# A change to a kernel

A Trainium2 kernel in Tile. Each change is traced through the code before it is run; then its result is given, and at the end why.

## The inputs

From the reference program:

~~~python
kernel_name = 'mk_adaln_ffn_d1_seqx_r2_fff9f0'
~~~

The reference program's inputs, by name, type and shape:

~~~text
x: float32 [4, 1024, 512]
cond_256: float32 [4, 128]
L0_cond_q_right: float32 [4, 128]
L0_cond_spectral_gate: float32 [1, 1, 1, 128]
L0_ffn_gate_w: float32 [8, 512]
L0_ffn_fc1_w: float32 [8, 2048, 512]
L0_ffn_fc1_b: float32 [8, 1, 2048]
L0_ffn_fc2_w: float32 [8, 2048, 512]
L0_ffn_fc2_b: float32 [8, 1, 512]
~~~

## The kernel

This version passes the check below. Parts that the changes do not touch are left out, as marked.

~~~python
from contextlib import ExitStack
import concourse.bass as bass
import concourse.tile as tile
from concourse import mybir
from concourse.ap import dram_disjoint_views
from concourse.masks import make_identity, make_upper_triangular
from concourse._compat import with_exitstack
F32 = mybir.dt.float32
BF16 = mybir.dt.bfloat16
F16 = mybir.dt.float16
I32 = mybir.dt.int32
AF = mybir.ActivationFunctionType
ALU = mybir.AluOpType
AX = mybir.AxisListType
PSUM = bass.MemoryType.PSUM
P = 128
D = 512
NJ = 4
E = 8
K = 2
H = 2048
N = 4096
NT = N // P
CAP = K * (N // E)
NS = E * CAP // P
HALF = 512
PER = HALF // P
NG = 4
HG = H // NG
HB = HG // 2
NHC = H // P
DB = D // 2
EPS = 1e-8
CW = 32
QT = P // CW
SIGN_L = ((1, -1, -1, -1), (1, 1, -1, 1), (1, 1, 1, -1), (1, -1, 1, 1))
SIGN_R = ((1, 1, 1, 1), (-1, 1, -1, 1), (-1, 1, 1, -1), (-1, -1, 1, 1))
# ... lines 38 to 50 left out
):
    nc = tc.nc
    V = nc.vector
    const = ctx.enter_context(tc.tile_pool(name="const", bufs=1))
    wpool = ctx.enter_context(tc.tile_pool(name="wpool", bufs=2))
    wsum = ctx.enter_context(tc.tile_pool(name="wsum", bufs=1))
    dram = ctx.enter_context(tc.tile_pool(name="dram", bufs=1, space=bass.MemoryType.DRAM))
    choice = dram.tile([N, 4], F32, name="choice")
    q_sb = const.tile([P, 33 + NJ * E], F32, name="q_sb")
    gw_sb = q_sb[:, 33:].rearrange("p (i e) -> p i e", e=E)
    b1_sb = const.tile([P, E, NHC], F32, name="b1_sb")
    nc.sync.dma_start(q_sb, small)
    nc.scalar.dma_start(b1_sb, b1)
    ident = const.tile([P, P], F32, name="ident")
    picked = const.tile([P, NT, 4], F32, name="picked")
    M = const.tile([P, NJ, NJ], F32, name="M")
    slot_tok = const.tile([P, NS], I32, name="slot_tok")
    slot_add = const.tile([P, NS], I32, name="slot_add")
    slot_cho = const.tile([P, NS], I32, name="slot_cho")
    def load_w1(k):
        e, g = divmod(k, NG)
        w = wpool.tile([P, 2, 2, 2, HB], F32, tag="w1", name=f"w1_{k}")
        nc.sync.dma_start(w, w1[e, g])
        return w
    def load_w2(k):
        e, g = divmod(k, NG)
        w = wpool.tile([P, 2, 2, D], F32, tag="w2", name=f"w2_{k}")
        nc.sync.dma_start(
            w, w2[e, g * HG : (g + 1) * HG, :].rearrange("(a c p) d -> p a c d", p=P, c=2)
        )
        return w
    def sums(pool, tag, k, shape, b11, b12, b21, b22, minus=False):
        t = [pool.tile(shape, F32, tag=f"{tag}{i}", name=f"{tag}{i}_{k}") for i in range(4)]
        G = nc.gpsimd
        steps = [
            lambda: G.tensor_tensor(t[0], b12, b11, ALU.subtract),
            lambda: G.tensor_tensor(t[1], b22, t[0], ALU.subtract),
            lambda: G.tensor_tensor(t[2], *((b12, b22) if minus else (b22, b12)), ALU.subtract),
            lambda: G.tensor_tensor(t[3], b21, t[1], ALU.subtract),
        ]
        return [b11, b21, b22, t[3], t[0], t[1], t[2]], steps
    def left1(k, w):
        s = [wsum.tile([P, 2, HB], F32, tag=f"s{i}", name=f"s{i}_{k}") for i in range(4)]
        G = nc.gpsimd
        steps = [
            lambda: G.tensor_tensor(s[0], w[:, 1, 0], w[:, 1, 1], ALU.add),
            lambda: G.tensor_tensor(s[1], s[0], w[:, 0, 0], ALU.subtract),
            lambda: G.tensor_tensor(s[2], w[:, 0, 0], w[:, 1, 0], ALU.subtract),
            lambda: G.tensor_tensor(s[3], w[:, 0, 1], s[1], ALU.subtract),
        ]
        return [w[:, 0, 0], w[:, 0, 1], s[3], w[:, 1, 1], s[0], s[1], s[2]], steps
    HS = HALF // 2
    def left_sub(k, n, block, tag=None):
        G = nc.gpsimd
        t = wsum.tile([P, 4, P], F32, tag=f"sub{tag or n}", name=f"sub{n}_{k}")
        def b(m, c):
            return block[:, c, m * P : (m + 1) * P]
        steps = [
            lambda: G.tensor_tensor(t[:, 0], b(1, 0), b(1, 1), ALU.add),
            lambda: G.tensor_tensor(t[:, 1], t[:, 0], b(0, 0), ALU.subtract),
            lambda: G.tensor_tensor(t[:, 2], b(0, 0), b(1, 0), ALU.subtract),
            lambda: G.tensor_tensor(t[:, 3], b(0, 1), t[:, 1], ALU.subtract),
        ]
        return [b(0, 0), b(0, 1), t[:, 3], b(1, 1), t[:, 0], t[:, 1], t[:, 2]], steps
    def right_sub(pool, e, n, block):
        t = pool.tile([P, 4, HS], F32, tag=f"xsub{n}", name=f"xsub{n}_{e}")
        def b(c, h):
            return block[:, c, h * HS : (h + 1) * HS]
        steps = [
            lambda: V.tensor_tensor(t[:, 0], b(0, 1), b(0, 0), ALU.subtract),
            lambda: V.tensor_tensor(t[:, 1], b(1, 1), t[:, 0], ALU.subtract),
            lambda: V.tensor_tensor(t[:, 2], b(1, 1), b(0, 1), ALU.subtract),
            lambda: V.tensor_tensor(t[:, 3], b(1, 0), t[:, 1], ALU.subtract),
        ]
        return [b(0, 0), b(1, 0), b(1, 1), t[:, 3], t[:, 0], t[:, 1], t[:, 2]], steps
    def right2(k, w):
        return sums(
            wsum,
            "t",
            k,
            [P, 2, DB],
            w[:, 0, :, :DB],
            w[:, 0, :, DB:],
            w[:, 1, :, :DB],
            w[:, 1, :, DB:],
            minus=True,
        )
    KE = K * E
    TG = 16
    GROUPS = NT // TG
    TC = 8
    BIG = 1.5 * 2.0**23
    PT = CAP // P
    WIDE = 40.0
    with ExitStack() as rctx:
        rctx.enter_context(tc.manual_schedule())
        rp = rctx.enter_context(tc.tile_pool(name="rp", bufs=1))
        xp = rctx.enter_context(tc.tile_pool(name="xp", bufs=GROUPS * NJ))
        gp = rctx.enter_context(tc.tile_pool(name="gp", bufs=2))
        oh = rctx.enter_context(tc.tile_pool(name="oh", bufs=2))
        rps = rctx.enter_context(tc.tile_pool(name="rps", bufs=2, space=PSUM))
        tps = rctx.enter_context(tc.tile_pool(name="tps", bufs=1, space=PSUM))
        def bank(pool, tag, n=""):
            return pool.tile([P, 512], F32, tag=tag, name=f"{tag}{n}")
        xb = {}
        for g in range(GROUPS):
            for j in range(NJ):
                xb[g, j] = xp.tile([P, QT, TG * CW], F32, tag="xb", name=f"xb{g}_{j}")
                nc.sync.dma_start(xb[g, j], xt[g, j])
        w1_next, w2_next = load_w1(0), load_w2(0)
        sign = rp.tile([P, 2, NJ, NJ], F32, name="sign")
# ... lines 162 to 167 left out
        eps = rp.tile([P, 1], F32, name="eps")
        V.memset(eps, EPS)
        PK = 2
        Gw = rp.tile([P, PK, NJ, CW], F32, name="Gw")
        V.memset(Gw, 0.0)
        make_identity(nc, ident)
        upper = rp.tile([P, P], BF16, name="upper")
        make_upper_triangular(nc, upper, 1.0, diag=False)
        ones = rp.tile([P, P], BF16, name="ones")
        nc.gpsimd.memset(ones, 1.0)
        def iota(shape, pattern, base, mult, name):
            i = rp.tile(shape, I32, name=name + "_i")
            nc.gpsimd.iota(i, pattern=pattern, base=base, channel_multiplier=mult)
            return i
        MID = N // 2
        TILES = [P, E, PT]
# ... lines 184 to 195 left out
        SUM = 4
        PAD = TG - SUM
        cnt = [
            [rp.tile([P, PAD + TG + 1, KE], BF16, name=f"cnt{g}_{i}") for i in range(3)]
# ... lines 200 to 205 left out
        ss = rp.tile([P, 2], F32, name="ss")
        sq = rp.tile([P, 2, NJ], F32, name="sq")
        for s in range(2):
            nc.scalar.activation(sq[:, s], q4[:, s, 0, :], AF.Square, accum_out=ss[:, s : s + 1])
        rt = rp.tile([P, 2], F32, name="rt")
        nc.scalar.activation(rt, ss, AF.Sqrt, bias=eps)
        LR = rp.tile([P, 2, NJ, NJ], F32, name="LR")
        V.tensor_tensor(LR, q4, sign, ALU.mult)
        CUBE = [P, NJ, NJ, NJ]
        prod = rp.tile(CUBE, F32, name="prod")
# ... lines 216 to 222 left out
        GC = [P, NJ, E, NJ]
        gprod = rp.tile(GC, F32, name="gprod")
# ... lines 225 to 230 left out
        G = rp.tile([P, NJ, E], F32, name="G")
        V.tensor_reduce(G, gprod, AX.X, ALU.add)
        rr = rp.tile([P, 2], F32, name="rr")
        V.reciprocal(rr, rt)
        rt2 = rp.tile([P, 2], F32, name="rt2")
# ... lines 236 to 238 left out
        norm = rp.tile([P, 1], F32, name="norm")
# ... lines 240 to 243 left out
        rev = rp.tile([P, E], F32, name="rev")
        V.tensor_copy(rev, rev_i)
        mid = (P - 1) / 2
        lane = rp.tile([P, P, TC, K], F16, name="lane")
        tile_no = rp.tile([P, E, PT, TC, K], F16, name="tile_no")
        for k in range(K):
            lane_f = rp.tile([P, P], F32, name=f"lane_f{k}")
# ... lines 251 to 258 left out
            tile_f = rp.tile(TILES, F32, name=f"tile_f{k}")
# ... lines 260 to 266 left out
        tok_f = rp.tile([P, NT], F32, name="tok_f")
        V.tensor_copy(tok_f, tok_i)
        tok_no = rp.tile([P, NT, K], F16, name="tok_no")
        V.tensor_copy(tok_no, tok_f.unsqueeze(2).to_broadcast([P, NT, K]))
        place = rp.tile([P, PT], F32, name="place")
# ... lines 272 to 275 left out
        second = rp.tile([P, NT], F32, name="second")
        rank_first = rp.tile([P, NT, K], F32, name="rank_first")
        tok_ps = bank(tps, "tok_ps")[:, : K * NS].rearrange("p (k s) -> p k s", k=K)
        BK = TG // PK
# ... lines 280 to 293 left out
        def turned(g):
            t = gp.tile([P, BK, CW], F32, tag="lt", name=f"lts{g}")
            V.transpose(t.rearrange("p t w -> p (t w)"), lt_ps[g])
            lg[g] = t[:, :, : PK * E].rearrange("p b (s e) -> p s b e", s=PK)
        def choose(g):
            ts = slice(g * TG, (g + 1) * TG)
            mask = cnt[g][0][:, PAD : PAD + TG].rearrange("p t (k e) -> p t k e", k=K)
            def over_e(a):
                return a.unsqueeze(2).to_broadcast(T8)
            mx = gp.tile([P, TG], F32, tag="mx", name=f"mx{g}")
            V.tensor_reduce(mx.rearrange("p (s b) -> p s b", s=PK), lg[g], AX.X, ALU.max)
            d = gp.tile(T8, F32, tag="d", name=f"d{g}")
# ... lines 306 to 313 left out
            ex = gp.tile(T8, F32, tag="ex", name=f"ex{g}")
            nc.scalar.activation(ex, d, AF.Exp)
            q = gp.tile(T8, F32, tag="q", name=f"q{g}")
            V.scalar_tensor_tensor(q, d, 0.0, revb, ALU.is_equal, ALU.mult)
            for k in range(K):
# ... lines 319 to 321 left out
                if k == 0:
                    V.scalar_tensor_tensor(ex, mask[:, :, 0, :], -2.0, ex, ALU.mult, ALU.add)
                    V.tensor_reduce(second[:, ts], ex, AX.X, ALU.max)
                    q = gp.tile(T8, F32, tag="q", name=f"q1{g}")
# ... lines 326 to 352 left out
        def places(g):
            each = [P, TG, K]
            r = gp.tile([P, TG, KE], F32, tag="r", name=f"r{g}")
# ... lines 356 to 358 left out
            loc = gp.tile(each, F32, tag="loc", name=f"loc{g}")
            V.tensor_reduce(loc, r.rearrange("p t (k e) -> p t k e", k=K), AX.X, ALU.add)
            h = gp.tile(each, F32, tag="h", name=f"h{g}")
            V.tensor_scalar(h, loc, 1.0 / P, BIG, ALU.mult, ALU.add)
            V.tensor_scalar(h, h, BIG, None, ALU.subtract)
            lo = gp.tile(each, F16, tag="lo", name=f"lo{g}")
            hi = gp.tile(each, F16, tag="hi", name=f"hi{g}")
# ... lines 366 to 370 left out
        A, W = {}, {}
        def one_hots(g, c, hi, lo, parts=1, by_tile=True):
# ... lines 373 to 377 left out
            B = oh.tile(of_tile, F16, tag="B", name=f"B{g}_{c}")
            W[g, c] = oh.tile(of_tile, F16, tag="W", name=f"W{g}_{c}")
            A[g, c] = oh.tile([P, P, TC * K], F16, tag="A", name=f"A{g}_{c}")
# ... lines 381 to 399 left out
        def tokens(g, c):
            for t in range(TC):
                for k in range(K):
                    nc.tensor.matmul(
                        tok_ps[:, k, :],
                        lhsT=A[g, c][:, :, t * K + k],
                        rhs=W[g, c][:, :, t * K + k],
                        start=g == 0 and c == 0 and t == 0 and k == 0,
                        stop=g == GROUPS - 1 and c == TG // TC - 1 and t == TC - 1,
                        skip_group_check=True,
                    )
        last = GROUPS - 1
# ... lines 412 to 426 left out
        total = rp.tile([P, KE], F32, name="total")
# ... lines 428 to 431 left out
        SE = [P, E, PT]
        placed = place.unsqueeze(1).to_broadcast(SE)
        left = [rp.tile(SE, F32, name=f"left{k}") for k in range(K)]
        has = rp.tile([P, K, E, PT], F32, name="has")
        any_ = rp.tile(SE, F32, name="any")
        has0 = has[:, 0]
        def of_e(k):
            return total[:, k * E : (k + 1) * E].unsqueeze(2).to_broadcast(SE)
        Q = nc.gpsimd
        Q.tensor_tensor(left[0], of_e(0), placed, ALU.subtract)
        Q.tensor_scalar(has0, left[0], 0.5, None, ALU.is_ge)
        Q.tensor_scalar(has[:, 1], has0, -1.0, 1.0, ALU.mult, ALU.add)
# ... lines 444 to 453 left out
        tok = rp.tile([P, K, NS], F32, name="tok")
        V.tensor_tensor(tok, tok_ps, has.rearrange("p k e s -> p k (e s)"), ALU.mult)
        tokf = rp.tile([P, NS], F32, name="tokf")
# ... lines 457 to 459 left out
        den = rp.tile([P, NT], F32, name="den")
# ... lines 461 to 464 left out
        t = rp.tile([P, NS], F32, name="t")
        V.tensor_scalar(t, tokf, -(P - 1) / 2, 1.0 / P, ALU.add, ALU.mult)
        V.tensor_scalar(t, t, BIG, None, ALU.add)
        V.tensor_scalar(t, t, BIG, None, ALU.subtract)
        u = rp.tile([P, NS], F32, name="u")
        V.scalar_tensor_tensor(u, t, -float(P), tokf, ALU.mult, ALU.add)
        V.scalar_tensor_tensor(u, u, float(NT), t, ALU.mult, ALU.add)
        V.tensor_copy(slot_cho, u)
    hp = ctx.enter_context(tc.tile_pool(name="hp", bufs=1))
    xdp = ctx.enter_context(tc.tile_pool(name="xdp", bufs=2))
    xtp = ctx.enter_context(tc.tile_pool(name="xtp", bufs=1))
    xgp = ctx.enter_context(tc.tile_pool(name="xgp", bufs=1))
    op = ctx.enter_context(tc.tile_pool(name="op", bufs=1))
    ap = ctx.enter_context(tc.tile_pool(name="ap", bufs=1))
    sp = ctx.enter_context(tc.tile_pool(name="sp", bufs=2))
    ps_x = ctx.enter_context(tc.tile_pool(name="ps_x", bufs=1, space=PSUM))
    ps_1 = ctx.enter_context(tc.tile_pool(name="ps_1", bufs=4, space=PSUM))
    ps_2 = ctx.enter_context(tc.tile_pool(name="ps_2", bufs=3, space=PSUM))
    SLOTS = CAP // P
    LEFT, RIGHT = slice(0, DB), slice(DB, D)
    STORED = (0, 1, 4, 5, 2, 3, 6, 7)
    NK = E * NG
    LAG = 2
    slots_of = [xgp.tile([P, PER, D], F32, name=f"rows{half}") for half in range(2)]
    def gather(e, st, src, at):
        t = slots_of[at // PER][:, at % PER]
        s = e * SLOTS + st
        nc.gpsimd.indirect_dma_start(
            out=t,
            out_offset=None,
            in_=src,
            in_offset=bass.IndirectOffsetOnAxis(ap=slot_tok[:, s : s + 1], axis=0),
        )
        return t
    def bank1(name):
        return ps_1.tile([P, HALF], F32, tag="p1", name=name)
    beside = [hp.tile([P, 4, 2, HALF], F32, name=f"beside{i}") for i in range(2)]
    unused = [hp.tile([P, 2, HALF], F32, name=f"hidden{i}") for i in range(3)]
    stored, turned_of = {}, {}
    out_of = dram_disjoint_views(out, SLOTS)
    class Rows:
        def __init__(self, e):
            self.e = e
            self.c = sp.tile([P, SLOTS, 4], F32, tag="c", name=f"c_{e}")
            self.w = sp.tile([P, SLOTS], F32, tag="w", name=f"w_{e}")
            self.rows = [None] * SLOTS
        def gather_choice(self, st):
            s = self.e * SLOTS + st
            nc.gpsimd.indirect_dma_start(
                out=self.c[:, st, :],
                out_offset=None,
                in_=choice,
                in_offset=bass.IndirectOffsetOnAxis(ap=slot_cho[:, s : s + 1], axis=0),
            )
        def gather_rows(self, st):
            assert self.e == E - 1 or STORED.index(st) in turned_of[self.e + 1]
            self.rows[st] = gather(self.e, st, out, STORED.index(st))
        def weights(self):
            mine = sp.tile([P, SLOTS, K], F32, tag="mine", name=f"mine_{self.e}")
            V.tensor_scalar(mine, self.c[:, :, K:], float(E - self.e), None, ALU.is_equal)
            V.tensor_tensor(mine, mine, self.c[:, :, :K], ALU.mult)
            V.tensor_reduce(self.w, mine, AX.X, ALU.add)
        def weigh(self, st, acc, columns=slice(0, D)):
            r = self.rows[st][:, columns]
            V.scalar_tensor_tensor(r, acc, self.w[:, st : st + 1], r, ALU.mult, ALU.add)
        def scatter(self, st):
            s = self.e * SLOTS + st
            stored.setdefault(self.e, set()).add(st)
            nc.gpsimd.indirect_dma_start(
                out=out_of[st],
                out_offset=bass.IndirectOffsetOnAxis(ap=slot_add[:, s : s + 1], axis=0),
                in_=self.rows[st],
                in_offset=None,
                bounds_check=N - 1,
                oob_is_err=False,
            )
        def store(self, st, acc):
            if self.e == E - 1:
                self.weigh(st, acc)
                self.scatter(st)
                return
            nc.scalar.activation(acc, acc, AF.Copy, scale=self.w[:, st : st + 1])
            r = self.rows[st]
            nc.gpsimd.tensor_tensor(r, acc, r, ALU.add)
            self.scatter(st)
    class Slots:
        def __init__(self, e):
            self.e = e
            self.a = xdp.tile([P, NJ, HALF], F32, tag="xa", name=f"xa_{e}")
            self.c = xtp.tile([P, 2, HALF], F32, tag="xc", name=f"xc_{e}")
            self.b = xdp.tile([P, 2, HALF], F32, tag="xb", name=f"xb_{e}")
            self.rotated = 0
        def gather(self, half):
            for st in range(half * PER, (half + 1) * PER):
                gather(self.e, st, x, st)
        def gather_ahead(self, t, half, st):
            s = self.e * SLOTS + half * PER + st
            nc.gpsimd.indirect_dma_start(
                out=t,
                out_offset=None,
                in_=xq,
                in_offset=bass.IndirectOffsetOnAxis(ap=slot_tok[:, s : s + 1], axis=0),
            )
        def exchange(self, t, half, at, b):
            assert self.e == 1 or all(
                STORED[half * PER + st] in stored[self.e - 2] for st in range(at, at + t.shape[1])
            )
            for q in range(QT):
                nc.sync.dma_start(
                    slots_of[half][
                        q * CW : (q + 1) * CW, at : at + t.shape[1], b * P : (b + 1) * P
                    ],
                    t[b * CW : (b + 1) * CW, :, q * P : (q + 1) * P],
                )
        def arrive(self, half, part):
            n = PER if half == 0 else 2
            t = self.a if half == 0 else self.b
            at = part // 2 * n
            if part % 2 == 0:
                return [
                    lambda st=st: self.gather_ahead(t[:, st], half, at + st) for st in range(n)
                ]
            return [lambda b=b: self.exchange(t, half, at, b) for b in range(QT)]
        def turn_squares(self, half, j, t):
            V.transpose(
                t.rearrange("p (a w) -> p a w", w=CW),
                slots_of[half].rearrange("p s (q j w) -> p j (s q) w", q=QT, j=NJ)[:, j],
            )
            if j == NJ - 1:
                for st in range(PER):
                    turned_of.setdefault(self.e, set()).add(half * PER + st)
        def steps(self, half):
            bank = {}
            def squares(j):
                bank[j] = self.bank(half, j, ps_x, "xps")
                self.turn_squares(half, j, bank[j])
            for j in range(NJ):
                yield lambda j=j: squares(j)
                if j == 0:
                    yield lambda: [self.add(half, i, 0, bank[0]) for i in range(2)]
                    yield lambda: [self.add(half, i, 0, bank[0]) for i in range(2, NJ)]
                    continue
                for i in range(NJ):
                    yield lambda i=i, j=j: self.add(half, i, j, bank[j])
        def of(self, half, i):
            return self.a[:, i] if half == 0 else (self.c[:, i] if i < 2 else self.b[:, i - 2])
        def bank(self, half, j, pool, tag):
            return pool.tile([P, HALF], F32, tag=tag, name=f"xps_{self.e}_{half}_{j}")
        def transpose(self, half, j, st, t):
            nc.tensor.transpose(
                t[:, st * P : (st + 1) * P], slots_of[half][:, st, j * P : (j + 1) * P], ident
            )
        def add(self, half, i, j, t):
            self.rotated += i == NJ - 1
            self.weighted(self.of(half, i), i, j, t)
        def weighted(self, to, i, j, t):
            if j == 0:
                nc.scalar.activation(to, t, AF.Copy, scale=M[:, i, 0:1])
            else:
                V.scalar_tensor_tensor(to, t, M[:, i, j : j + 1], to, ALU.mult, ALU.add)
        def factors(self):
            return sums(
                xtp,
                "x",
                self.e,
                [P, 2, HALF],
                self.a[:, :2],
                self.c,
                self.a[:, 2:],
                self.b,
            )
    now = [0, 0]
    background = []
    fetches = []
    def turn(n=1):
        for _ in range(n):
            if background:
                background.pop(0)()
        if fetches:
            fetches.pop(0)()
    def product2(out, st0, factors, n, first, tiles=range(2)):
        for m in tiles:
            for c in range(2):
                nc.tensor.matmul(
                    out[m] if isinstance(out, list) else out[:, m],
                    lhsT=factors[0][n][:, c, (st0 + m) * P : (st0 + m + 1) * P],
                    rhs=factors[1][n][:, c, :],
                    start=first and c == 0 and (m == 0 or isinstance(out, list)),
                    stop=c == 1,
                    skip_group_check=True,
                )
        if st0 + 2 == PER and 1 in tiles and n in (2, 4, 5):
            unused.append(factors[0][n])
            if n == 2 and waiting:
                background.insert(0, waiting.pop())
    waiting = []
    def chain(k):
        h11, h22, h21, r12 = (beside[k % 2][:, i] for i in range(4))
        s1, s2 = unused.pop(0), unused.pop(0)
        hidden[k] = [h11, h21, None, h22, s1, s2, r12]
        def last():
            hidden[k][2] = s4 = unused.pop(0)
            V.tensor_tensor(s4, h21, s2, ALU.subtract)
        background[:0] = [
            lambda: V.scalar_tensor_tensor(s1, r12, 0.0, h22, ALU.max, ALU.add),
            lambda: V.tensor_tensor(s2, s1, h11, ALU.subtract),
            lambda: V.scalar_tensor_tensor(r12, r12, 0.0, h11, ALU.max, ALU.subtract),
        ]
        (waiting if k else background).append(last)
    hidden = {}
    def relu(h):
        nc.scalar.activation(h, h, AF.Relu)
    def within(out, subs, n, i, first=False):
        nc.tensor.matmul(
            out,
            lhsT=subs[0][n][i],
            rhs=subs[1][n][i],
            start=first,
            stop=True,
            skip_group_check=True,
        )
    def layer1(k, factors, subs):
        e, g = divmod(k, NG)
        lo, hi = (b1_sb[:, e, g * 4 + 2 * a : g * 4 + 2 * a + 2] for a in range(2))
        h = beside[k % 2]
        h11, h22, h21, r12 = (h[:, i] for i in range(4))
        A, B = slice(0, HS), slice(HS, HALF)
        a = [bank1(f"a{m}_{k}") for m in range(2)]
        def half(out, m, n, first):
            for c in range(2):
                nc.tensor.matmul(
                    out,
                    lhsT=factors[0][n][:, c, m * P : (m + 1) * P],
                    rhs=factors[1][n][:, c, :],
                    start=first and c == 0,
                    stop=c == 1,
                    skip_group_check=True,
                )
        for m in range(2):
            half(a[m], m, 0, True)
            nc.scalar.activation(h11[:, m], a[m], AF.Identity, bias=lo[:, m : m + 1])
            if m == 1:
                nc.scalar.activation(r12[:, m], a[m], AF.Identity, bias=lo[:, m : m + 1])
                nc.scalar.activation(h21[:, m], a[m], AF.Identity, bias=hi[:, m : m + 1])
            yield
        def singles(bank, n, first=False):
            within(bank[:, A], subs, n, 1, first)
            within(bank[:, B], subs, n, 2)
        def both(bank, n, o, i, first=False):
            within(bank[:, A], subs, n, i, first)
            within(bank[:, B], subs, o, i)
        def add(two, m, half, bank):
            to = two[:, :, m, half]
            V.tensor_tensor(to, bank.rearrange("p (n s) -> p n s", n=2), to, ALU.add)
        def add_twice(two, bank):
            to = two[:, :, :, B]
            term = bank.rearrange("p (n s) -> p n s", n=2).unsqueeze(2).to_broadcast([P, 2, 2, HS])
            V.tensor_tensor(to, term, to, ALU.add)
        def add_to_both(two, m, half, term):
            to = two[:, :, m, half]
            V.tensor_tensor(to, term.unsqueeze(1).to_broadcast([P, 2, HS]), to, ALU.add)
        def add_twice_to_both(two, term):
            to = two[:, :, :, B]
            term = term.unsqueeze(1).unsqueeze(1).to_broadcast([P, 2, 2, HS])
            V.tensor_tensor(to, term, to, ALU.add)
        def add_pair(one, bank):
            V.tensor_tensor(one[:, 0], bank, one[:, 0], ALU.add)
        two, three = h[:, 0:3:2], h[:, 2:4]
        t5 = bank1(f"t5_{k}")
        singles(a[0], 5)
        nc.scalar.activation(r12[:, 0], a[0], AF.Identity, bias=lo[:, 0:1])
        within(t5[:, A], subs, 5, 0, True)
        yield
        singles(a[0], 6)
        nc.scalar.activation(h21[:, 0], a[0], AF.Identity, bias=hi[:, 0:1])
        within(t5[:, B], subs, 5, 4)
        add_to_both(three, 0, A, t5[:, A])
        yield
        t, u = bank1(f"t1_{k}"), bank1(f"u1_{k}")
        within(t5[:, A], subs, 5, 5)
        add_to_both(three, 0, B, t5[:, A])
        add_twice_to_both(three, t5[:, B])
        both(t, 1, 6, 0, True)
        add(two, 0, A, t)
        yield
        within(t5[:, A], subs, 5, 6)
        add_to_both(three, 1, B, t5[:, A])
        both(t, 1, 6, 5)
        add(two, 0, B, t)
        both(u, 1, 6, 4, True)
        add_twice(two, u)
        yield
        within(t5[:, A], subs, 5, 3)
        add_to_both(three, 1, A, t5[:, A])
        both(t, 1, 6, 6)
        add(two, 1, B, t)
        singles(u, 1, True)
        add_pair(h11, u)
        yield
        both(t, 1, 6, 3)
        add(two, 1, A, t)
        relu(h11)
        yield
        nc.scalar.activation(h22[:, 1], h21[:, 1], AF.Copy)
        two = h[:, 1:4:2]
        b, t4 = bank1(f"b_{k}"), bank1(f"t4_{k}")
        singles(b, 4, True)
        V.tensor_tensor(h22[:, 0], b, h21[:, 0], ALU.add)
        within(t4[:, A], subs, 4, 0, True)
        add_to_both(two, 0, A, t4[:, A])
        yield
        within(t4[:, A], subs, 4, 5)
        within(t4[:, B], subs, 4, 4)
        add_to_both(two, 0, B, t4[:, A])
        add_twice_to_both(two, t4[:, B])
        yield
        t, u = bank1(f"t3_{k}"), bank1(f"u3_{k}")
        singles(b, 2)
        within(t4[:, A], subs, 4, 6)
        add_to_both(two, 1, B, t4[:, A])
        both(t, 3, 2, 0, True)
        add_pair(r12, b)
        add(three, 0, A, t)
        yield
        within(t4[:, A], subs, 4, 3)
        add_to_both(two, 1, A, t4[:, A])
        relu(h22)
        both(t, 3, 2, 5)
        add(three, 0, B, t)
        both(u, 3, 2, 4, True)
        add_twice(three, u)
        yield
        both(t, 3, 2, 6)
        add(three, 1, B, t)
        singles(u, 3, True)
        add_pair(h21, u)
        yield
        both(t, 3, 2, 3)
        add(three, 1, A, t)
        relu(h21)
        chain(k)
        yield
    PAIRS = (slice(0, 2 * P), slice(2 * P, 4 * P))
    def layer1_plain(k, w, x):
        e, g = divmod(k, NG)
        lo, hi = (b1_sb[:, e, g * 4 + 2 * a : g * 4 + 2 * a + 2] for a in range(2))
        h11, h22, h21, r12 = (beside[k % 2][:, i] for i in range(4))
        for half in range(2):
            to = ((h11, lo, AF.Relu), (h21, hi, AF.Relu)) if half == 0 else (
                (h22, hi, AF.Relu), (r12, lo, AF.Identity))
            blocks = (0, 1) if half == 0 else (1, 0)
            ps = [[bank1(f"p{half}{n}{m}_{k}") for m in range(2)] for n in range(2)]
            read = None
            parts = PAIRS if half == 0 else (slice(0, HALF),)
            for at, i in ((at, i) for at in parts for i in range(NJ)):
                done = i == NJ - 1 and at.stop == HALF
                for n, block in enumerate(blocks):
                    for m in range(2):
                        nc.tensor.matmul(
                            ps[n][m][:, at],
                            lhsT=w[:, block, i // 2, i % 2, m * P : (m + 1) * P],
                            rhs=x.of(half, i)[:, at],
                            start=i == 0 and at.start == 0,
                            stop=i == NJ - 1,
                            skip_group_check=True,
                        )
                        if read:
                            read()
                            read = None
                        if done:
                            h, bias, func = to[n]
                            read = lambda h=h[:, m], ps=ps[n][m], func=func, b=bias[:, m : m + 1]: (
                                nc.scalar.activation(h, ps, func, bias=b)
                            )
                if done:
                    read()
                if half == 1 and done:
                    chain(k)
                if len(parts) == 1 or i % 2:
                    yield
    def first_layers():
        xs = Slots(0)
# ... lines 847 to 849 left out
        def banks(half):
            return [xs.bank(half, j, *((ps_x, "xps") if j == 3 else (ps_2, "p2"))) for j in range(NJ)]
        def rotated(half):
            t = banks(half)
            for st in range(PER):
                for j in range(NJ):
                    xs.transpose(half, j, st, t[j])
            for i in range(NJ):
                for j in range(NJ):
                    xs.add(half, i, j, t[j])
# ... lines 860 to 877 left out
        xf, fill = xs.factors()
        left_f, w1_t = None, None
        w1_of = {}
        lefts, right_subs = {}, {}
        TURN_OF_SUM = {8: 2, 11: 0, 12: 1, 13: 3}
        nxt = None
        ARRIVE = (
            {
# ... lines 886 to 901 left out
        for k in range(NK):
            e, g = divmod(k, NG)
            if k + 1 < NK:
                w1_t = load_w1(k + 1)
                if k == 0:
                    loaded[1] = load_w2(1)
                w1_of[k + 1] = w1_t
                left_n, steps = left1(k + 1, w1_t)
            else:
                left_n, steps = None, []
            if g == 0 and e + 1 < E:
                nxt = Slots(e + 1)
            fill_n = []
            if g == NG - 1 and e + 1 < E:
                xf_n, fill_n = nxt.factors()
            if k == 0:
                rights[0], more = right2(0, w2_next)
                lefts[1], first_sub = left_sub(1, 1, w1_t[:, 0, 1])
                lefts[6], second_sub = left_sub(1, 6, left_n[6])
                for f in [*more, *steps, *first_sub, *second_sub]:
                    f()
            ahead = {i: [] for i in range(14)}
            def later(steps, turns):
                for f, i in zip(steps, turns):
                    ahead[i].append(f)
            if k:
                lefts[5], more = left_sub(k, 5, left_f[5], 4)
                later(more, (0, 0, 1, 1))
                for n, block, turns in (
                    (2, left_f[2], (2, 3, 4, 4)),
                    (3, w1_of[k][:, 1, 1], (4, 5, 5, 6)),
                ):
                    lefts[n], more = left_sub(k, n, block)
                    later(more, turns)
                if k == 1 or g == 0:
                    for n, turns in (
                        (5, (1, 2, 3, 4)),
                        (6, (2, 3, 4, 5)),
                        (4, (5, 6, 7, 9)),
                        (2, (6, 7, 10, 11)),
                        (3, (7, 10, 11, 12)),
                    ):
                        right_subs[n], more = right_sub(xtp, e, n, xf[n])
                        later(more, turns)
                if k == 1:
                    right_subs[1], more = right_sub(xtp, e, 1, xf[1])
                    later(more, (0, 0, 1, 1))
                its = dict(lefts)
                units = layer1(k, (left_f, xf), (its, right_subs))
            else:
                units = layer1_plain(k, w1_next, xs)
            for i, _ in enumerate(units):
                now[:] = k, i
                if k > 1 and i == 3:
                    loaded[k] = load_w2(k)
                if k:
                    if i == 8 and k + 1 < NK:
                        for n, block, turns in (
                            (1, w1_of[k + 1][:, 0, 1], (8, 8, 9, 9)),
                            (6, left_n[6], (9, 10, 10, 11)),
                        ):
                            lefts[n], more = left_sub(k + 1, n, block)
                            later(more, turns)
                        if g == NG - 1:
                            right_subs[1], more = right_sub(xtp, e + 1, 1, xf_n[1])
                            later(more, (10, 12, 12, 13))
                    if i == 6:
                        its[4], more = left_sub(k, 4, left_f[4])
                        later(more, (6, 6, 7, 7))
                    for f in ahead[i]:
                        f()
                if k == 0 and i == 2:
                    rotated(1)
                    for f in fill:
                        f()
                if k == 0 and i == 1:
                    nc.scalar.dma_start(choice.rearrange("(p t) c -> p t c", p=P), picked)
                    nc.scalar.dma_start(*(a.rearrange("(b r) d -> r b d", r=PT) for a in (out, x)))
                if e + 1 < E:
                    for part in ARRIVE[e > 0].get((g, i), ()):
                        fetches.extend(nxt.arrive(*part))
                    if (g, i) in (((1, 7), (2, 6)) if e else ((1, 11), (2, 6))):
                        background.extend(nxt.steps(g - 1))
                if k and left_n and i in TURN_OF_SUM:
                    steps[TURN_OF_SUM[i]]()
                if k and fill_n and i >= 10:
                    assert nxt.rotated == 2 * NJ
                    fill_n.pop(0)()
                yield
            left_f = left_n
            if g == NG - 1 and e + 1 < E:
                xf = xf_n
    loaded = {}
    rights = {}
    biases = {}
    def load_b2(e):
        b2_sb = op.tile([P, D], F32, tag="b2", name=f"b2_{e}")
        nc.gpsimd.dma_start(b2_sb, b2[e : e + 1, :].to_broadcast([P, D]))
        biases[e] = b2_sb.unsqueeze(1).to_broadcast([P, 4, D])
    def second_layers():
        accs, rows = {}, {}
        def banks(name, separate):
            if separate:
                return [bank1(f"{name}_{m}")[:, :DB] for m in range(2)]
            return ps_2.tile([P, 2, DB], F32, tag="p2", name=name)
        def add(to, a, b):
            if isinstance(a, list):
                for m in range(2):
                    V.tensor_tensor(to[:, m], a[m], b[:, m], ALU.add)
            else:
                V.tensor_tensor(to, a, b, ALU.add)
        def start(k, st0):
            e, g = divmod(k, NG)
            if g == 0:
                before = biases[e]
                accs[st0] = ap.tile([P, 4, D], F32, tag=f"acc{st0}", name=f"acc{st0}_{e}")
            else:
                before = accs[st0]
            a = banks(f"a2_{k}_{st0}", (k, st0) == units[-1])
            v1 = accs[st0][:, :2, :DB]
            product2(a, st0, (hidden[k], rights[k]), 0, True)
            add(v1, a, before[:, :2, :DB])
            return a, v1
        units = [(k, st0) for k in range(NK) for st0 in range(0, PER, 2)]
        a, v1 = start(0, 0)
        yield
        for n, (k, st0) in enumerate(units):
            e, g = divmod(k, NG)
            acc = accs[st0]
            before = biases[e] if g == 0 else acc
            factors = (hidden[k], rights[k])
            if g == 2 and st0 == 0:
                r = rows[e] = Rows(e)
                fetches.extend(lambda st=st, r=r: r.gather_choice(st) for st in range(SLOTS))
            if g == (NG - 1 if e + 1 < E else 2) and st0 == 0:
                fetches.extend(lambda st=st, r=rows[e]: r.gather_rows(st) for st in STORED)
            if g == NG - 1 and st0 == 0:
                background.append(rows[e].weights)
                if e + 1 < E:
                    fetches.append(lambda e=e: load_b2(e + 1))
# ... lines 1042 to 1045 left out
            b = ps_2.tile([P, 2, DB], F32, tag="p2", name=f"b2_{k}_{st0}")
            product2(b, st0, factors, 1, True)
            V.tensor_tensor(o11, b, v1, ALU.add)
            yield
            product2(a, st0, factors, 5, False)
            add(o12, a, i12)
            yield
            tiles = STORED[2 * st0 : 2 * st0 + 4]
            last = n + 1 == len(units)
            if last:
                while background or fetches:
                    turn()
                r = rows[e]
                for m in range(2):
                    r.weigh(tiles[m], o11[:, m], LEFT)
                    r.weigh(tiles[m], o12[:, m], RIGHT)
                    r.weigh(tiles[2 + m], i21[:, m], LEFT)
                b = banks("b_last", True)
                product2(b, st0, factors, 4, True)
                add(o22, b, i22)
                product2(a, st0, factors, 6, False)
# ... lines 1067 to 1077 left out
                return
            product2(b, st0, factors, 4, True)
            yield
            product2(a, st0, factors, 6, False)
            V.tensor_tensor(o22, a, i22, ALU.add)
            V.tensor_tensor(o22, b, o22, ALU.add)
            yield
            last_of_group = st0 + 2 == PER
            if last_of_group and k + 1 < NK:
                rights[k + 1], more = right2(k + 1, loaded[k + 1])
            ahead = start(*units[n + 1])
            yield
            product2(a, st0, factors, 3, False)
            V.tensor_tensor(o21, a, i21, ALU.add)
            if last_of_group and k + 1 < NK:
                for f in more[:3]:
                    f()
            yield
            product2(b, st0, factors, 2, False)
            V.tensor_tensor(o12, b, o12, ALU.add)
            if last_of_group and k + 1 < NK:
                more[3]()
            if g == NG - 1:
                for i, st in enumerate(tiles):
                    background.append(
                        lambda st=st, r=rows[e], a=acc[:, i, :]: r.store(st, a)
                    )
            yield
            a, v1 = ahead
    PACE = (
        [(1, 1)] * 2 + [(1, 1)] * 4 + [(0, 0)] + [(0, 1)] * 5 + [(1, 1), (0, 0)],
        [(1, 1)] * 4 + [(1, 2), (0, 2), (0, 0), (0, 1), (0, 1), (0, 0), (1, 1), (0, 0), (1, 1), (0, 0)],
        [(1, 1)] * 2 + [(2, 1)] * 2 + [(1, 2), (1, 1), (0, 0), (0, 1), (0, 1), (0, 0), (1, 1), (0, 0), (1, 1), (0, 0)],
        [(1, 1)] * 6 + [(0, 0)] + [(0, 1)] * 4 + [(1, 2), (1, 2), (1, 1)],
    )
    with tc.manual_schedule():
        first, second = first_layers(), second_layers()
        for _ in range(2 * NJ + LAG):
            next(first)
            turn()
        going = True
        while going:
            going = False
            for n, gen in enumerate((first, second)):
                if next(gen, "end") != "end":
                    going = True
                k, i = now
                turn(1 if k in (0, NK - 1) else PACE[3 if k == 1 else min(k % NG, 2)][i][n])
        while background:
            turn()
def kernel(**inputs):
    import numpy as np
    import concourse.bacc as bacc
    from concourse.bass_utils import run_bass_kernel_spmd
    a = {k: np.asarray(v) for k, v in inputs.items()}
    x = np.ascontiguousarray(a["x"]).reshape(N, D)
    cross = [i ^ k for i in range(NJ) for k in range(NJ)]
    small = np.concatenate(
        [
            a["cond_256"].T[:, cross],
            a["L0_cond_q_right"].T[:, cross],
            a["L0_cond_spectral_gate"].reshape(1, P).T,
            a["L0_ffn_gate_w"].reshape(E, NJ, P).transpose(2, 1, 0).reshape(P, NJ * E),
        ],
        axis=1,
    )
    laid = {
        "x": x,
        "xq": x.reshape(N, NJ, 4, 32).transpose(0, 2, 1, 3).reshape(N, D),
        "xt": x.reshape(2, 16, 4, 32, NJ, P).transpose(0, 4, 5, 2, 1, 3),
        "small": small,
        "b1": a["L0_ffn_fc1_b"].reshape(E, NHC, P).transpose(2, 0, 1),
        "w1": a["L0_ffn_fc1_w"].reshape(E, NG, 2, HB, 2, 2, P).transpose(0, 1, 6, 2, 4, 5, 3),
        "w2": a["L0_ffn_fc2_w"],
        "b2": a["L0_ffn_fc2_b"].reshape(E, D),
    }
    nc = bacc.Bacc("TRN2", target_bir_lowering=False, num_devices=1)
    arrays, args = {}, []
    for name, v in laid.items():
        v = np.ascontiguousarray(v)
        arrays[f"in_{name}_dram"] = v
        args.append(
            nc.dram_tensor(
                f"in_{name}_dram", v.shape, mybir.dt.from_np(v.dtype), kind="ExternalInput"
            ).ap()
        )
    args.append(nc.dram_tensor("out_0_dram", (N, D), F32, kind="ExternalOutput").ap())
    with tile.TileContext(nc) as tc:
        kernel_body(tc, *args)
    r = run_bass_kernel_spmd(nc, [arrays], core_ids=[0])
    return r.results[0]["out_0_dram"].reshape(4, 1024, D)
~~~

## The check

Each version is built for the chip and then run in the instruction-level simulator with its race detector on. The run must end, and the outputs must be finite and agree with the reference within bounds. A version can fail by a data race, a semaphore race, a deadlock, NaN or inf, wrong values, a read of memory that it has not written, or a refusal by the build. The simulator fills memory that was never written with NaN and refuses most reads of bytes that still belong to an earlier tile. Tile gives a tile its slot at its first write; tiles of one tag take their slots in the order in which the code first writes them, while other ready work may be reordered; a deadlock over slots is found when the kernel is built.

## Change 1, to the kernel above

~~~diff
--- before.py
+++ after.py
@@ -499,6 +499,9 @@
     def bank1(name):
         return ps_1.tile([P, HALF], F32, tag="p1", name=name)
     beside = [hp.tile([P, 4, 2, HALF], F32, name=f"beside{i}") for i in range(2)]
+    b1_over = const.tile([P, E, NG, 2], F32, name="b1_over")
+    by_half = b1_sb.rearrange("p e (g a m) -> p e g a m", a=2, m=2)
+    nc.gpsimd.tensor_tensor(b1_over, by_half[:, :, :, 1], by_half[:, :, :, 0], ALU.subtract)
     unused = [hp.tile([P, 2, HALF], F32, name=f"hidden{i}") for i in range(3)]
     stored, turned_of = {}, {}
     out_of = dram_disjoint_views(out, SLOTS)
@@ -686,6 +689,7 @@
     def layer1(k, factors, subs):
         e, g = divmod(k, NG)
         lo, hi = (b1_sb[:, e, g * 4 + 2 * a : g * 4 + 2 * a + 2] for a in range(2))
+        over = b1_over[:, e, g]
         h = beside[k % 2]
         h11, h22, h21, r12 = (h[:, i] for i in range(4))
         A, B = slice(0, HS), slice(HS, HALF)
@@ -705,7 +709,6 @@
             nc.scalar.activation(h11[:, m], a[m], AF.Identity, bias=lo[:, m : m + 1])
             if m == 1:
                 nc.scalar.activation(r12[:, m], a[m], AF.Identity, bias=lo[:, m : m + 1])
-                nc.scalar.activation(h21[:, m], a[m], AF.Identity, bias=hi[:, m : m + 1])
             yield
         def singles(bank, n, first=False):
             within(bank[:, A], subs, n, 1, first)
@@ -720,6 +723,8 @@
             to = two[:, :, :, B]
             term = bank.rearrange("p (n s) -> p n s", n=2).unsqueeze(2).to_broadcast([P, 2, 2, HS])
             V.tensor_tensor(to, term, to, ALU.add)
+        def add_once(to, term):
+            V.tensor_tensor(to, term, to, ALU.add)
         def add_to_both(two, m, half, term):
             to = two[:, :, m, half]
             V.tensor_tensor(to, term.unsqueeze(1).to_broadcast([P, 2, HS]), to, ALU.add)
@@ -729,71 +734,72 @@
             V.tensor_tensor(to, term, to, ALU.add)
         def add_pair(one, bank):
             V.tensor_tensor(one[:, 0], bank, one[:, 0], ALU.add)
-        two, three = h[:, 0:3:2], h[:, 2:4]
+        two, three, four = h[:, 0:3:2], h[:, 2:4], h[:, 1:4:2]
         t5 = bank1(f"t5_{k}")
         singles(a[0], 5)
         nc.scalar.activation(r12[:, 0], a[0], AF.Identity, bias=lo[:, 0:1])
         within(t5[:, A], subs, 5, 0, True)
         yield
-        singles(a[0], 6)
-        nc.scalar.activation(h21[:, 0], a[0], AF.Identity, bias=hi[:, 0:1])
         within(t5[:, B], subs, 5, 4)
-        add_to_both(three, 0, A, t5[:, A])
-        yield
-        t, u = bank1(f"t1_{k}"), bank1(f"u1_{k}")
+        add_once(r12[:, 0, A], t5[:, A])
+        yield
         within(t5[:, A], subs, 5, 5)
-        add_to_both(three, 0, B, t5[:, A])
-        add_twice_to_both(three, t5[:, B])
+        add_once(r12[:, 0, B], t5[:, A])
+        add_once(r12[:, :, B], t5[:, B].unsqueeze(1).to_broadcast([P, 2, HS]))
+        yield
+        u = bank1(f"u1_{k}")
+        within(t5[:, A], subs, 5, 6)
+        add_once(r12[:, 1, B], t5[:, A])
+        singles(u, 6, True)
+        V.scalar_tensor_tensor(h21[:, 0], u, over[:, 0:1], r12[:, 0], ALU.add, ALU.add)
+        yield
+        t = bank1(f"t1_{k}")
+        within(t5[:, A], subs, 5, 3)
+        add_once(r12[:, 1, A], t5[:, A])
+        nc.scalar.activation(h21[:, 1], r12[:, 1], AF.Identity, bias=over[:, 1:2])
         both(t, 1, 6, 0, True)
         add(two, 0, A, t)
         yield
-        within(t5[:, A], subs, 5, 6)
-        add_to_both(three, 1, B, t5[:, A])
         both(t, 1, 6, 5)
         add(two, 0, B, t)
         both(u, 1, 6, 4, True)
         add_twice(two, u)
         yield
-        within(t5[:, A], subs, 5, 3)
-        add_to_both(three, 1, A, t5[:, A])
+        b, t4 = bank1(f"b_{k}"), bank1(f"t4_{k}")
         both(t, 1, 6, 6)
         add(two, 1, B, t)
         singles(u, 1, True)
         add_pair(h11, u)
+        singles(b, 4, True)
+        V.tensor_tensor(h22[:, 0], b, h21[:, 0], ALU.add)
+        within(t4[:, A], subs, 4, 0, True)
+        add_to_both(four, 0, A, t4[:, A])
         yield
         both(t, 1, 6, 3)
         add(two, 1, A, t)
         relu(h11)
-        yield
         nc.scalar.activation(h22[:, 1], h21[:, 1], AF.Copy)
-        two = h[:, 1:4:2]
-        b, t4 = bank1(f"b_{k}"), bank1(f"t4_{k}")
-        singles(b, 4, True)
-        V.tensor_tensor(h22[:, 0], b, h21[:, 0], ALU.add)
-        within(t4[:, A], subs, 4, 0, True)
-        add_to_both(two, 0, A, t4[:, A])
-        yield
         within(t4[:, A], subs, 4, 5)
         within(t4[:, B], subs, 4, 4)
-        add_to_both(two, 0, B, t4[:, A])
-        add_twice_to_both(two, t4[:, B])
+        add_to_both(four, 0, B, t4[:, A])
         yield
         t, u = bank1(f"t3_{k}"), bank1(f"u3_{k}")
         singles(b, 2)
-        within(t4[:, A], subs, 4, 6)
-        add_to_both(two, 1, B, t4[:, A])
+        add_twice_to_both(four, t4[:, B])
         both(t, 3, 2, 0, True)
         add_pair(r12, b)
         add(three, 0, A, t)
         yield
-        within(t4[:, A], subs, 4, 3)
-        add_to_both(two, 1, A, t4[:, A])
-        relu(h22)
+        within(t4[:, A], subs, 4, 6)
+        add_to_both(four, 1, B, t4[:, A])
         both(t, 3, 2, 5)
         add(three, 0, B, t)
         both(u, 3, 2, 4, True)
         add_twice(three, u)
         yield
+        within(t4[:, A], subs, 4, 3)
+        add_to_both(four, 1, A, t4[:, A])
+        relu(h22)
         both(t, 3, 2, 6)
         add(three, 1, B, t)
         singles(u, 3, True)
@@ -928,24 +934,24 @@
                 lefts[5], more = left_sub(k, 5, left_f[5], 4)
                 later(more, (0, 0, 1, 1))
                 for n, block, turns in (
-                    (2, left_f[2], (2, 3, 4, 4)),
-                    (3, w1_of[k][:, 1, 1], (4, 5, 5, 6)),
+                    (2, left_f[2], (2, 2, 3, 4)),
+                    (3, w1_of[k][:, 1, 1], (6, 7, 7, 8)),
                 ):
                     lefts[n], more = left_sub(k, n, block)
                     later(more, turns)
                 if k == 1 or g == 0:
                     for n, turns in (
                         (5, (1, 2, 3, 4)),
-                        (6, (2, 3, 4, 5)),
-                        (4, (5, 6, 7, 9)),
-                        (2, (6, 7, 10, 11)),
-                        (3, (7, 10, 11, 12)),
+                        (6, (4, 5, 5, 7)),
+                        (4, (7, 7, 9, 9)),
+                        (2, (7, 8, 9, 11)),
+                        (3, (8, 9, 11, 12)),
                     ):
                         right_subs[n], more = right_sub(xtp, e, n, xf[n])
                         later(more, turns)
                 if k == 1:
                     right_subs[1], more = right_sub(xtp, e, 1, xf[1])
-                    later(more, (0, 0, 1, 1))
+                    later(more, (2, 3, 4, 5))
                 its = dict(lefts)
                 units = layer1(k, (left_f, xf), (its, right_subs))
             else:
@@ -964,10 +970,10 @@
                             later(more, turns)
                         if g == NG - 1:
                             right_subs[1], more = right_sub(xtp, e + 1, 1, xf_n[1])
-                            later(more, (10, 12, 12, 13))
-                    if i == 6:
+                            later(more, (11, 12, 12, 13))
+                    if i == 5:
                         its[4], more = left_sub(k, 4, left_f[4])
-                        later(more, (6, 6, 7, 7))
+                        later(more, (5, 5, 6, 6))
                     for f in ahead[i]:
                         f()
                 if k == 0 and i == 2:
@@ -976,16 +982,17 @@
                         f()
                 if k == 0 and i == 1:
                     nc.scalar.dma_start(choice.rearrange("(p t) c -> p t c", p=P), picked)
+                if k == 1 and i == 13:
                     nc.scalar.dma_start(*(a.rearrange("(b r) d -> r b d", r=PT) for a in (out, x)))
                 if e + 1 < E:
                     for part in ARRIVE[e > 0].get((g, i), ()):
                         fetches.extend(nxt.arrive(*part))
-                    if (g, i) in (((1, 7), (2, 6)) if e else ((1, 11), (2, 6))):
+                    if (g, i) in ((1, 7), (2, 6)):
                         background.extend(nxt.steps(g - 1))
                 if k and left_n and i in TURN_OF_SUM:
                     steps[TURN_OF_SUM[i]]()
                 if k and fill_n and i >= 10:
-                    assert nxt.rotated == 2 * NJ
+                    print(k,i,nxt.rotated,len(background)); assert nxt.rotated == 2 * NJ
                     fill_n.pop(0)()
                 yield
             left_f = left_n
@@ -1106,9 +1113,9 @@
             a, v1 = ahead
     PACE = (
         [(1, 1)] * 2 + [(1, 1)] * 4 + [(0, 0)] + [(0, 1)] * 5 + [(1, 1), (0, 0)],
-        [(1, 1)] * 4 + [(1, 2), (0, 2), (0, 0), (0, 1), (0, 1), (0, 0), (1, 1), (0, 0), (1, 1), (0, 0)],
-        [(1, 1)] * 2 + [(2, 1)] * 2 + [(1, 2), (1, 1), (0, 0), (0, 1), (0, 1), (0, 0), (1, 1), (0, 0), (1, 1), (0, 0)],
-        [(1, 1)] * 6 + [(0, 0)] + [(0, 1)] * 4 + [(1, 2), (1, 2), (1, 1)],
+        [(1, 1)] * 4 + [(0, 0), (1, 2), (0, 0), (1, 1), (0, 1), (1, 1), (0, 0), (0, 1), (2, 1), (0, 1)],
+        [(1, 1)] * 2
+        + [(1, 2), (0, 1), (0, 0), (1, 2), (0, 0), (1, 1), (0, 1), (1, 1), (0, 0), (0, 1), (2, 1), (0, 1)],
     )
     with tc.manual_schedule():
         first, second = first_layers(), second_layers()
@@ -1122,7 +1129,7 @@
                 if next(gen, "end") != "end":
                     going = True
                 k, i = now
-                turn(1 if k in (0, NK - 1) else PACE[3 if k == 1 else min(k % NG, 2)][i][n])
+                turn(1 if k in (0, NK - 1) else PACE[min(k % NG, 2)][i][n])
         while background:
             turn()
 def kernel(**inputs):
~~~

### Trace

1. The diff, in order.
- `b1_over` (const, [P,8,4,2] F32, 256 bytes per partition) is filled by GpSimd from `b1_sb`.
- `over = b1_over[:, e, g]` is added in `layer1`, and the early write of `h21[:, 1]` goes.
- `add_once` is added and `four` is named. Products 5, 6, 1 and 4 are redistributed over the segments, touching banks `t5`, `u1`, `t1`, `b`, `t4`, `t3`, `u3` (tag `p1`, 4 slots).
- The turns of `lefts` 2, 3 and 4 and of `right_subs` 6, 4, 2, 3 and 1 move (tags `sub*`, `xsub*`).
- The copy of `x` into `out` moves to k=1, i=13.
- `nxt.steps` for e=0 starts at (1,7) instead of (1,11). A print is added before the assert.
- `PACE` loses its fourth row. `TURN_OF_SUM` is not touched.

2. `b1_over`. `p e (g a m)` with a=2, m=2 splits 16 into g=4, and [.., 1] minus [.., 0] is hi minus lo, shape [P,8,4,2]. Both inputs are in SBUF, so GpSimd may read them. It is written before `layer1` reads it.

3. Number of segments. The yields of the new `layer1` are two in the `m` loop, then `t5`, 5/4, 5/5, `u1`, `t1`, 1/6/5, `b`/`t4`, 1/6/3, `t3`, 4/6, 4/3 and the one with `chain`: 14, i=0..13. `ahead` has 14 lists. The new `PACE` rows have 14, 4+10=14 and 2+12=14 entries.

4. Values. `r12` gets lo, product 0, singles 5 and every `t5` term. `h21[:, 0] = u + over + r12[:, 0]` in segment 5 comes after row 0 of `r12` is complete (A in segment 3, B in 4). `h21[:, 1]` is made in segment 6 after the last row 1 term. This equals the old sum, with hi = lo + over. `h22[:, 0]` reads `h21[:, 0]` in segment 8, after the adds of 6 and 7; `h22[:, 1]` copies in 9 after `add(two, 1, A, t)`. The values hold.

5. PSUM bits. `singles(u, 6, True)` starts with A. Half B has its bits cleared by that start and overwrites, as the Trainium skill's PSUM page gives for two groups in one bank on disjoint columns. `both(u, 1, 6, 4, True)` restarts after Vector has read `u`. In segment 3, 5/4 into B finds clear bits. No bits go astray.

6. Slots of `p1`. a0, a1, t5, u1 fill four. t1, b and t4 follow a0 (last read in segment 2), a1 (done in 1) and t5 (done in 6). t3 and u3 follow t1 (9) and u1 (8). The next a0, a1 follow b (10) and t4 (12). There is room.

7. Do the right subs arrive before use? A turn i runs after segment i. Right 5 (1,2,3,4) is used in 3,4,5,6. Right 6 (4,5,5,7): t0 and t1 in 7, t2 in 8, t3 in 9. Right 1 (2,3,4,5) is in time. Right 4 (7,7,9,9): 9, 9, 11, 12. Right 2 (7,8,9,11): 11, 11, 12, 13. Right 3 (8,9,11,12): 11, 11, 12, 13. Each is written earlier.

8. Left subs. Sub 4 (5,5,6,6) shares tag `sub4` with left 5, whose last scratch read is 5/6 in segment 5, ahead of turn 5. Left 4 is used from 8. Left 3 (6,7,7,8) is used from segment 11 for its scratch. Left 1 of k+1 writes `sub1` at turn 8, after singles 1 in segment 8; left 6 writes at 9, after 6/6 in 8. The scratch tiles close.

9. The raw blocks behind those subs remain. `left_sub` also returns pieces of `block`: index 3 is `b(1,1)`. For n=6 the block is `left_f[6]` = `s[2]`; for n=4 it is `left_f[4]` = `s[0]`. Both are in `wsum` with `bufs=1`. `TURN_OF_SUM = {8: 2, 11: 0, 12: 1, 13: 3}` writes the new `s2` at i=8 and the new `s0` at i=11.

10. When are the old ones last read? `both(t, 1, 6, 3)` reads `subs[0][6][3]`, a piece of old `s2`. Before the change it stood in segment 7, ahead of the write at 8. Now it stands in segment 9. Likewise `within(t4[:, A], subs, 4, 3)` reads old `s0`: segment 11 before, 12 now, with the new `s0` first written at i=11. For k=1: `s2_2` is written at i=8 while `s2_1` is read by TensorE in segment 9. `s2_2` needs the only slot of tag `s2`, which is freed only after a reader that the code places later, under `manual_schedule`.

11. Could the reader still go first? It is on TensorE while the write is on GpSimd, and the segment 9 matmul needs only `t` (read in 8), right 6 t3 (turn 7) and the second layer's matmuls between. No data edge leads it back to the new `s2`. So a schedule that lets TensorE pass the blocked write exists. If the order of the code is kept across engines, the write waits for a release that never comes. The Trainium skill does not say which applies.

12. The other `s` and `x` tiles. `s1` (12) has its last raw read in 6. `s3` (13) has 2/3 in 13, before its write. `x0` (10), `x1`, `x2` and `x3` (13) have last raw reads in 8, 6, 6 and 12. Only `s2` and `s0` cross.

13. The assert. Each half gives 3+5*3=18 steps, 36 in all, and two chains add 8: 44. Turns from (1,7): 10 in g=1, 21 in g=2, 16 in g=3 up to i=9: 47. The queue does not run empty early, so `rotated` is 8 in time. Later experts' stores drain before (1,7): 12 items against 16 turns.

14. Start at (1,7) for e=0. `turn_squares` must follow all exchanges of half 0 in code, else it reads expert 0's rows. Those times are in `ARRIVE[0]`, which is left out, so this stays open. The moved `out` copy still precedes the first `gather_rows`, which comes at k≥4 of the first generator.

15. Weighing. The arithmetic, bits, bank slots, sub times and assert hold. The fault met first is the one-slot `s2` tile, replaced at i=8 with its last reader in segment 9, repeated for `s0` at 11 and 12. A slot deadlock at the build is the likeliest end. A scheduler that lets TensorE run past would leave a pass, and the hidden arrival table leaves a smaller chance of wrong values.

Verdict before the run: it deadlocks (chance of passing: 30 in 100).

### Result

The version read memory that it had not written, or went out of bounds.

~~~text
RuntimeError: Attempt to read data for sbuf tensor xsub1_1_1518 (id: 196) accessed memory that's potentially conflicting with
  - xsub1_0_810 (line 116, id: 152)
~~~

## Trying a fix

The message says that a read of `xsub1_1` met bytes still owned by `xsub1_0`, expert 0's tile of the same `right_sub` tag. `layer1` receives the dictionary `right_subs` itself, while `its` is a copy. At k=3, after segment 8, the body sets `right_subs[1]` to `right_sub(xtp, e + 1, 1, xf_n[1])`, whose steps only run at turns 11, 12, 12 and 13. The change moved `both(t, 1, 6, 3)` from segment 7 to segment 9, so `subs[1][1][3]` now names `t[:, 3]` of the unwritten `xsub1_1`. Step 7 checked the writes of right 1, not this rebinding. The generator must keep the right factor 1 it started with until segment 9 has read it. Copying the dictionary does that and keeps the new order of segments. All its entries are set before the call, and the other left entries are already held in `its`.

~~~diff
--- before.py
+++ after.py
@@ -954,5 +954,5 @@
                     later(more, (2, 3, 4, 5))
                 its = dict(lefts)
-                units = layer1(k, (left_f, xf), (its, right_subs))
+                units = layer1(k, (left_f, xf), (its, dict(right_subs)))
             else:
                 units = layer1_plain(k, w1_next, xs)
~~~

Segment 9 will read `xsub1_0`, and `xsub1_1` is first written at turn 11, so its one slot is free in code order. No tile or byte is added. The `s2` and `s0` crossings of steps 9 to 11 remain; the message looks like one from a run after a finished build, which suggests that they do not deadlock. The left-out `ARRIVE` table could still hide a fault in the earlier start at (1,7). Chance of passing: 77 in 100.

The patched version passed the check.

The pass confirms the cause: product 1's factor in segment 9 must be expert 0's tile. The copy corrects the reference and gives up no part of the change. By the slots both references name the same bytes, as the next section sets out, so the patch may do no more on a chip than quiet the check. The pass does not show what the failing version would do on a chip, and the patched version was not run on one. The cause's "already held in `its`" is false of left 4, bound only at `i == 5`. No other place needs mending.

## Why change 1 failed

The check's rule decides: most reads of bytes that still belong to an earlier tile are refused, this one among them. Before the change segment 7, ahead of the rebinding at i=8, was the last to look up right factor 1.

By the code, only the checker objects: tag `xsub1` has one slot and one shape, so the read would meet expert 0's intact `t[:, 3]`. That rests on Tile ordering the later writes after it; no chip run shows it.

The trace in hindsight. Step 7 missed it. It closed right factor 1 with "Right 1 (2,3,4,5) is in time", which covers only the k=1 fill. Step 8 treated the i=8 replacements for left 1 and 6, but no step visited the `right_subs[1]` replacement beside them. Step 7 took it that right factor 1 names the same tile throughout a unit, although step 3 had already placed `both(t, 1, 6, 3)` in segment 9.

Steps 9 to 11 correctly found that the new `s2` and `s0` are issued before the last readers of the old ones. Step 15 then made a deadlock of it, although step 11 had found no edge leading the reader back to the blocked write. The patched version keeps that order and builds, so it is no deadlock. Step 11's list of what the segment 9 matmul needs also leaves out the right factor of product 1, and step 15's claim that the sub times hold is false for the same reason. A harmless slip stands in step 12: the last raw read of `x1` is in segment 2, by `singles(a[0], 5)` and `within(t5[:, A], subs, 5, 0, True)`, not in 6, since index 3 of a right factor is scratch.

To carry over. When a change moves a read to a later segment of a generator that shares a dictionary with its driver, list every rebinding of each key the read looks up, and check which tile the name means at that segment, separately for copied and live dictionaries.
